# A change to a kernel

A Trainium2 kernel in raw Bass. Each change is traced through the code before it is run; then its result is given, and at the end why.

## The inputs

From the reference program:

~~~python
kernel_name = 'mk_xattn_ffn_d2_seqx_r8_94d4c2'
~~~

The reference program's inputs, by name, type and shape:

~~~text
x: float32 [4, 256, 256]
ctx_2048: float32 [4, 256, 256]
mask_BxSxS2_ff0: float32 [4, 256, 256]
L0_ffn_w_gate_up: float32 [2048, 256]
L0_ffn_w_proj: float32 [256, 1024]
L1_xattn_wq: float32 [256, 256]
L1_xattn_bq: float32 [256]
L1_xattn_wk: float32 [256, 256]
L1_xattn_bk: float32 [256]
L1_xattn_wv: float32 [256, 256]
L1_xattn_bv: float32 [256]
L1_xattn_wo: float32 [256, 256]
L1_xattn_bo: float32 [256]
L1_ffn_ln_w: float32 [256]
L1_ffn_ff_ln_w: float32 [256]
L1_ffn_wq: float32 [256, 2048]
L1_ffn_wk: float32 [256, 512]
L1_ffn_wv: float32 [256, 512]
L1_ffn_wo: float32 [2048, 256]
L1_ffn_wg: float32 [256, 16]
L1_ffn_w1: float32 [16, 256, 256]
L1_ffn_w3: float32 [16, 256, 256]
L1_ffn_w2: float32 [16, 256, 256]
~~~

## The kernel

This version passes the check below. Parts that the changes do not touch are left out, as marked.

~~~python
import concourse.bass as bass
from concourse import mybir
from contextlib import ExitStack
F32 = mybir.dt.float32
F16 = mybir.dt.float16
BF16 = mybir.dt.bfloat16
I32 = mybir.dt.int32
U16 = mybir.dt.uint16
ALU = mybir.AluOpType
ACT = mybir.ActivationFunctionType
AX = mybir.AxisListType
P = 128
B, S, D = 4, 256, 256
TOKENS = B * S
T = TOKENS // P
KB = D // P
TB = S // P
CHUNK = 512
# ... lines 19 to 34 left out
SLOT = 32
XG = XH * SLOT // P
XU = XG * TB
NH, NG, HD = 32, 8, 64
GH = NH // NG
AU = NG * TB
QF = NH * HD
OB = QF // P
NE = 16
TOP_K = 4
WS = 64.0
NEG = -1e30
ARENA = 38912
TILES = NE + TOKENS * TOP_K // P
SLOT0 = 14336
EW = 3 * KB * D
HROW = 2 * D + 2 * NE
YROWS = TOKENS * TOP_K + 1 + TILES * P
GROUP_AT = (TOKENS * 2 + 1, TOKENS * 3 + 1, TOKENS, 0)
# ... lines 54 to 59 stand in the diff
        def sb(name, shape, dt):
            return top.enter_context(nc.sbuf_tensor(name, shape, dt))
        def sem(name):
            return top.enter_context(nc.semaphore(name))
        x = sb("x", [P, T, D], F32)
        xn = sb("xn", [P, T, D], F32)
        work = sb("work", [P, T, D], F32)
        work2 = sb("work2", [P, T, D], F32)
        xt_hi = sb("xt_hi", [P, KB, TOKENS], F16)
        xt_lo = sb("xt_lo", [P, KB, TOKENS], F16)
        ct_hi = sb("ct_hi", [P, B, KB, S], F16)
        ct_lo = sb("ct_lo", [P, B, KB, S], F16)
        ident = sb("ident", [P, P], F32)
        ident_bf = sb("ident_bf", [P, P], BF16)
        ident_h = sb("ident_h", [P, P], F16)
        group_ones = sb("group_ones", [P, P], BF16)
        causal = sb("causal", [P, P], BF16)
# ... lines 77 to 110 left out
        def carver(at, end):
            def carve(shape, dt):
                nonlocal at
                size = 1
                for n in shape:
                    size *= n
                words = size * (4 if dt in (F32, I32) else 2) // 4
                assert at + words <= end, (at, words, end)
                v = arena[:, at:at + words]
                at += words
                if dt != F32:
                    v = v.bitcast(dt)
                names = "abcd"[:len(shape)]
                if len(shape) > 1:
                    v = v.rearrange(f"p ({' '.join(names)}) -> p {' '.join(names)}",
                                    **{n: s for n, s in zip(names, shape)})
                return v
            return carve
# ... lines 129 to 161 left out
        wo_hi = carver(14336, 16384)([OB, D], F16)
        wo_lo = carver(9216, 11264)([OB, D], F16)
        ckv = carver(20480, 22528)
        wkv_hi = ckv([2, KB, NG * HD], F16)
        wkv_lo = ckv([2, KB, NG * HD], F16)
# ... lines 167 to 177 left out
        c2 = carver(28672, 37888)
        masked = c2([2, 4, S], F32)
        xp = c2([2, 4, S], F32)
        xpt = c2([2, TB, 4 * P], F32)
        xnm = c2([4, 4], F32)
        mask = carver(35072, 37120)([B, TB, S], F32)
# ... lines 184 to 205 stand in the diff
        slot_ids = route[:, 0:64].bitcast(F16)
        tile_ids = route[:, 64:88].bitcast(F16)
        first_base = route[:, 97:113]
# ... lines 209 to 222 left out
        order = c6([T * NE], F32)
# ... lines 224 to 228 left out
        place = c6([T * NE], F32)
# ... lines 230 to 237 left out
        index = c6([TILES], I32)
# ... lines 239 to 254 left out
        ps = top.enter_context(nc.psum_tensor("ps", [P, 8, 512], F32))[:, :, :]
        ps_h = ps.bitcast(F16)
# ... lines 257 to 338 left out
        proj = sem("proj")
        rope_parts = sem("rope_parts")
        roped = sem("roped")
        tok_hi = sem("tok_hi")
        tok_split = sem("tok_split")
        kb_zeroed = sem("kb_zeroed")
        v_ready = sem("v_ready")
        tok_transposed = sem("tok_transposed")
        qt_act = sem("qt_act")
        qt_vec = sem("qt_vec")
        a_scores = sem("a_scores")
        a_max = sem("a_max")
        a_exp = sem("a_exp")
        a_pt_trans = sem("a_pt_trans")
        a_pt = sem("a_pt")
        a_pt2 = sem("a_pt2")
        a_o = sem("a_o")
        a_rec = sem("a_rec")
        a_o_read = sem("a_o_read")
        a_norm = sem("a_norm")
        ot_hi_ready = sem("ot_hi_ready")
        wo_out = sem("wo_out")
        x4_added = sem("x4_added")
# ... lines 362 to 394 left out
        y_store = nc.dram_tensor("y_store", (YROWS, D), F32, kind="Internal").ap()
# ... lines 396 to 399 left out
        FW_LAG = 2
        def bank_like(bank, dst):
# ... lines 402 to 411 stand in the diff
                return [(st, a["wq"].rearrange("(k p) h -> k p h", p=P)[i])]
            if i == 2:
                halves = st.rearrange("p (w k h) -> p w k h", w=2, k=KB)
                return [(halves[:, j, :, :], a[n].rearrange("(k p) h -> p k h", p=P)) for j, n in enumerate(("wk", "wv"))]
            o = (i - 3) * (OB // 2)
            return [(st.rearrange("p (o d) -> p o d", d=D),
                     a["wo"].rearrange("(o p) d -> p o d", p=P)[:, o:o + OB // 2, :])]
# ... lines 419 to 425 left out
        def stage_wait(eng, i):
            eng.wait_ge(stage_loaded[i % 2], 16 * sum(FW_DMAS[i % 2:i + 1:2]))
        def load_expert(sp, a, e):
            dst = e_raw[e % 2].rearrange("p (k w h) -> p k w h", k=KB, w=3)
            for j, name in enumerate(("w1", "w3", "w2")):
                src = a[name].rearrange("e (k p) h -> e p k h", p=P)[e]
                sp.dma_start(dst[:, :, j, :], src).then_inc(stage_loaded[e % 2], 16)
# ... lines 433 to 437 left out
        def hidden_weights(slot, half, k):
            at = half * EW + k * 3 * D
            return w_exp[:, slot, at:at + 2 * D]
        def down_weights(slot, half, k):
            at = half * EW + k * 3 * D + 2 * D
            return w_exp[:, slot, at:at + D]
        @block.sync
        def _(sp):
# ... lines 446 to 516 left out
        def _(pool):
# ... lines 518 to 570 left out
            def cross_k_lo(b):
                for g in range(XG):
# ... lines 573 to 576 left out
                    nc.gpsimd.tensor_tensor(kl[:, g, :], ky[:, g, :], kh[:, g, :], ALU.subtract).then_inc(xk_ready, 1)
            pool.wait_ge(xw_loaded, 80)
            nc.gpsimd.tensor_scalar(mask, mask, -1.0, 1.0, ALU.mult, ALU.mult).then_inc(mask_negated, 1)
            def cut_expert(e):
                raw, cut = e_raw[e % 2], e_cut[e % 2]
                pool.wait_ge(stage_loaded[e % 2], 16 * sum(FW_DMAS[e % 2::2]) + 48 * (e // 2 + 1))
                if e >= 2:
                    pool.wait_ge(e_kept[e % 2], 16 * (e // 2))
                for dst in (cut[:, 0:EW], raw):
                    parts = dst.rearrange("p (k c) -> p k c", k=KB)
                    src = raw.rearrange("p (k c) -> p k c", k=KB)
# ... lines 588 to 592 left out
                nc.gpsimd.tensor_tensor(cut[:, EW:2 * EW], raw, cut[:, 0:EW], ALU.subtract).then_inc(e_cut_ready, 1)
# ... lines 594 to 609 left out
            link(nc.gpsimd.tensor_tensor(shifted[:, :], shifted[:, :], meanvar[:, :, 1], ALU.mult))
            link(nc.gpsimd.tensor_scalar(shifted[:, :], shifted[:, :], LN_EPS, 0.0, ALU.add, ALU.add))
# ... lines 612 to 642 stand in the diff
                .then_inc(trash_made, 1)
            for c in range(2):
                ts = slice(c * TC, (c + 1) * TC)
                pool.wait_ge(h_hi_made, c + 1)
                nc.gpsimd.tensor_tensor(hrow[:, ts, D:2 * D], work[:, ts, :], hrow[:, ts, 0:D], ALU.subtract)\
# ... lines 648 to 667 left out
        def _(act):
            for i in range(PIECES):
                act.wait_ge(w0_loaded[i], 16)
                nc.scalar.activation(w_abs[:, i, :], w32[:, i, :], ACT.Abs).then_inc(w0_cast, 1)
                nc.scalar.activation(w_bf[:, i, :], w32[:, i, :], ACT.Copy).then_inc(w0_cast, 1)
            def group_means(i):
                act.wait_ge(w0_sums, i + 1)
                nc.scalar.activation(w_sc[:, i // 4, (i % 4) * 512:(i % 4) * 512 + 512], ps[:, 4 + i % 4, :],
                                     ACT.Copy, scale=1.0 / 64).then_inc(w0_scale, 1)
# ... lines 677 to 684 left out
            for k in range(KB):
                act.wait_ge(q_transposed, k + 1)
                nc.scalar.activation(q_t[:, k, :], ps_bf[:, k, :], ACT.Copy).then_inc(qt_ready, 1)
            nc.scalar.activation(ct_hi[:, :, :, :], ctx32, ACT.Copy, scale=WS).then_inc(ct_hi_ready, 1)
            act.wait_ge(fp8_scale_set, 1)
            for t in range(T):
                act.wait_ge(fp8_product, t + 1)
                for m in range(2):
                    nc.scalar.activation(work[:, t, m * P:(m + 1) * P], ps[:, (t % 4) * 2, m * P:(m + 1) * P],
                                         ACT.Copy, scale=fp8_scale[:, t, 0, m:m + 1]).then_inc(fp8_first, 1)
# ... lines 695 to 719 left out
            for i, dst in enumerate((xwq_hi[:, 0, :], xwq_hi[:, 1, :], xwo_hi[:, :, :])):
                act.wait_ge(x8w_transposed, i + 1)
                nc.scalar.activation(dst, bank_like(4 + i, dst), ACT.Copy, scale=WS).then_inc(xw_hi_ready, 1)
            act.wait_ge(const_loaded, CONSTS)
            nc.scalar.activation(wg_hi[:, :, :], wg[:, :, :], ACT.Copy, scale=WS).then_inc(xw_hi_ready, 1)
            split_hi(1, None)
            act.wait_ge(bq4_ready, 1)
            def cross_hi(b, dst, bank, projected, bias, scale, signal):
                for g in range(XG):
                    act.wait_ge(projected, b * XG + g // 2 * 2 + 2)
                    nc.scalar.activation(dst[:, g, :], ps[:, bank + g // 2, (g % 2) * S:(g % 2) * S + S], ACT.Identity,
                                         bias=bias[:, g:g + 1], scale=scale).then_inc(signal, 1)
            def cross_q(b):
                cross_hi(b, qh, 0, xq_proj, bq4, -0.25 / WS, xq_h)
            def cross_k(b):
                cross_hi(b, kh, 2, xk_proj, bk, 1.0 / (WS * WS), xk_h)
                for g in range(2, XG):
                    nc.scalar.activation(ky[:, g, :], ps[:, 3, (g % 2) * S:(g % 2) * S + S], ACT.Identity,
                                         bias=bk[:, g:g + 1], scale=1.0 / (WS * WS)).then_inc(xk_y2, 1)
            def exponentials(b, i):
                n = b * XU + i
                act.wait_ge(x_masked, n + 1)
                if i >= 2 or not isinstance(b, int) or b:
                    act.wait_ge(x_pt_trans, n - 1)
                for h in range(4):
                    nc.scalar.activation(xp[:, i % 2, h, :], masked[:, i % 2, h, :], ACT.Exp,
                                         bias=xnm[:, i % 4, h:h + 1], scale=-1.0).then_inc(x_exp, 1)
            def cross_attend(b, more):
                def pt_second(u):
                    n = b * XU + u
                    act.wait_ge(x_pt_trans, n + 1)
                    if u >= 2:
                        act.wait_ge(x_o, n - 1)
                    nc.scalar.activation(xpt[:, u % 2, 1, :], ps[:, 5, :], ACT.Copy).then_inc(x_pt2, 1)
# ... lines 754 to 773 left out
            exponentials(0, 0)
            exponentials(0, 1)
            with act.Fori(0, B - 1) as b:
                cross_attend(b, True)
# ... lines 778 to 842 stand in the diff
            act.wait_ge(src_ready, 5)
            row_hi(0)
# ... lines 845 to 847 left out
            nc.scalar.activation(expw, expw, ACT.Exp).then_inc(logits_exp, 1)
            def turned_in(i):
# ... lines 850 to 852 left out
                nc.scalar.activation(xg[:, i % 2, :, :].rearrange("p k q -> p (k q)"), ps_h[:, i % 2, 0:2 * KB * P],
                                     ACT.Copy).then_inc(xg_ready, 1)
            def turned_act(i):
# ... lines 856 to 858 left out
                nc.scalar.activation(act_t[:, i % 2, :, :].rearrange("p k q -> p (k q)"), ps_h[:, 4 + i % 2, 0:2 * KB * P],
                                     ACT.Copy).then_inc(act_t_ready, 1)
            turned_in(0)
            for i in range(TILES):
# ... lines 863 to 872 left out
                nc.scalar.activation(act_hi[:, i % 2, :], ps[:, 2 + i % 2, 0:D], ACT.Copy).then_inc(m_act_hi, 1)
            turned_act(TILES - 1)
        @block.vector
        def _(vec):
# ... lines 877 to 882 left out
            def stat(t, src):
                nc.vector.bn_stats(stats[:, t, :], src[:, t, :]).then_inc(stat_made, 1)
# ... lines 885 to 1112 left out
            def cross_attend(b, more):
# ... lines 1114 to 1131 left out
                for t in range(TB):
                    vec.wait_ge(x_turned_back, b * TB + t + 1)
                    o = ps[:, 4 + t, :].rearrange("p (h d) -> p h d", d=SLOT)
                    nc.vector.reciprocal(xrec[:, t, :].unsqueeze(2), o[:, :, XD:XD + 1]).then_inc(x_rec, 1)
# ... lines 1136 to 1152 left out
            for t in range(T):
# ... lines 1154 to 1156 left out
                if t:
                    vec.wait_ge(xo_added, t)
                    stat(t - 1, x)
            vec.wait_ge(xo_added, T)
            stat(T - 1, x)
            vec.wait_ge(e_cut_ready, NE)
            for i in range(2):
                vec.wait_ge(e_kept[i], 16 * NE // 2)
# ... lines 1165 to 1179 stand in the diff
                                        sin[:, t, 0:half].unsqueeze(1).broadcast_to([P, 8, half]), ALU.mult)
# ... lines 1181 to 1251 stand in the diff
            nc.vector.tensor_tensor(x[:, T - TB:T, :], x[:, T - TB:T, :], xn[:, T - TB:T, :], ALU.add)
            split_lo(4, ff_ln_w)
# ... lines 1254 to 1283 left out
            nc.vector.tensor_tensor(hrow[:, :, 2 * D:].bitcast(F32), by_token(expw),
                                    wsum.unsqueeze(2).broadcast_to(tokens), ALU.mult).then_inc(h_rows, 1)
            vec.wait_ge(counted, 1)
            before = ps[:, 5, 0:T * NE]
# ... lines 1288 to 1376 left out
        def _(pe):
# ... lines 1378 to 1470 left out
            def products(dst, pairs):
                n = 0
                for (ah, al), (bh, bl) in pairs:
                    for l, r in ((ah, bh), (ah, bl), (al, bh)):
                        last = mm(dst, l, r, start=(n == 0), stop=(n == 3 * len(pairs) - 1))
                        n += 1
                return last
# ... lines 1478 to 1574 left out
            for t in range(T):
                rows = slice(t * P, (t + 1) * P)
                if t >= 4:
                    pe.wait_ge(xo_added, t - 3)
                products(ps[:, 4 + t % 4, 0:D],
                         [((xt_hi[:, k, rows], xt_lo[:, k, rows]), (xwo_hi[:, k, :], xwo_lo[:, k, :]))
                          for k in range(KB)]).then_inc(xo_out, 1)
            pe.wait_ge(xo_added, T)
# ... lines 1583 to 1698 stand in the diff
            for t in range(T):
                rows = slice(t * P, (t + 1) * P)
                last = products(ps[:, 4, t * NE:(t + 1) * NE],
                                [((xt_hi[:, k, rows], xt_lo[:, k, rows]), (wg_hi[:, k, :], wg_lo[:, k, :]))
# ... lines 1703 to 1804 left out
    half = HD // 2
# ... lines 1806 to 1841 left out
~~~

## The check

Each version is built for the chip and then run in the instruction-level simulator with its race detector on. The run must end, and the outputs must be finite and agree with the reference within bounds. A version can fail by a data race, a semaphore race, a deadlock, NaN or inf, wrong values, a read of memory that it has not written, or a refusal by the build. The simulator fills memory that was never written with NaN and refuses most reads of bytes that still belong to an earlier tile. The race detector takes semaphore waits and drains, with what follows from them, as order. Queue order serves between TensorE's matmuls and transposes, except in the row-tile case below; on another engine it does not order a compute instruction's write after an earlier compute instruction's read, whatever the distance. It also counts as data races, when nothing orders them, two engines on one PSUM bank and 32-partition quadrant, reads included; two matmuls from different row tiles of one tiling mode into one bank and quadrant; and two Pool instructions in which different Q7 cores both read or both write the same 16 partitions, the cores being counted from each operand's start partition. A wait on an engine's compute instruction covers its earlier compute instructions. Most reads of SBUF or PSUM bytes last written under another tensor's name are refused, padding included.

## Change 1, to the kernel above

~~~diff
--- before.py
+++ after.py
@@ -54,6 +54,40 @@
 GBUF = 8
 AHEAD = 7
 YBUF = 4
+UNITS = B * AU
+KEY, VAL = 0, 5
+def in_place_order():
+    first = [(KEY, 0), (KEY, 1), (1, 0), (1, 1), (VAL, 0), (VAL, 1), (2, 0), (2, 1)]
+    order = [(0, c, t, -1) for c, t in first]
+    own = [(3, 0), (3, 1), (4, 0), (4, 1)]
+    following = [(KEY, 0), (KEY, 1), (VAL, 0), (VAL, 1), (1, 0), (1, 1), (2, 0), (2, 1)]
+    at = [0, 1, 2, 4, 5, 6, 8, 9, 10, 12, 13, 14]
+    for b in range(B):
+        groups = [(b, c, t) for c, t in own] + [(b + 1, c, t) for c, t in following if b + 1 < B]
+        order += [g + (b * AU + u,) for g, u in zip(groups, at)]
+    return order
+SIDE = in_place_order()
+SIDE_BANK = [(7, 6, 5, 2, 1, 0, 7, 6)[n] if n < 8 else 7 for n in range(len(SIDE))]
+ROPES = [n for n, g in enumerate(SIDE) if g[1] != VAL]
+VALS = [n for n, g in enumerate(SIDE) if g[1] == VAL]
+QS = [n for n, g in enumerate(SIDE) if g[1] not in (KEY, VAL)]
+QRING = 4
+def turns_in_order():
+    order = [(0, 0, -1, 4, "act"), (0, 1, -1, 3, "vec"), (1, 0, -1, 4, "act"), (1, 1, -1, 3, "vec"),
+             (2, 0, -1, 4, "act"), (3, 0, -1, 3, "vec")]
+    at = {(3, 0): 2, (3, 1): 3, (4, 0): 5, (4, 1): 7, (1, 0): 13, (1, 1): 14, (2, 0): 15, (2, 1): 17}
+    keys = {(0, 0): 8, (0, 1): 9, (1, 0): 10, (1, 1): 11}
+    later = []
+    for n, (b, c, t, _) in enumerate(SIDE):
+        if n < 4 or c == VAL:
+            continue
+        if c == KEY:
+            later += [(n, h, (b - 1) * AU + keys[t, h]) for h in range(2)]
+        else:
+            later.append((n, 0, t if n < 8 else (b - 1 if c < 3 else b) * AU + at[c, t]))
+    later.sort(key=lambda r: r[2])
+    return order + [(n, h, u, 4, "act" if u % 2 else "vec") for n, h, u in later]
+TURNS = turns_in_order()
 def build(nc, a, out):
     top = ExitStack()
     with top:
@@ -184,22 +218,21 @@
         xrec = c2([TB, XH], F32)
         c3 = carver(0, 9216)
         qt = c3([NH, S], F16)
-        kat = c3([NG, S], F16)
-        ot_hi, ot_lo = ([c3([OB, P], F16) for _ in range(TB)] for _ in range(2))
+        kat = [c3([NG, S], F16) for _ in range(2)]
+        kbt = [c3([NG, S], F16) for _ in range(2)]
+        ot_hi = c3([4, 2, P], F16)
+        ot_lo = c3([4, 2, P], F16)
         c4 = carver(11264, 14336)
-        kbt = c4([NG, S], F16)
-        ap_ = [c4([GH, S], F32), c4([GH, S], F32)]
+        ap_ = [c4([GH, S], F32) for _ in range(3)]
         c5 = carver(28672, 37888)
-        ap_.append(c5([GH, S], F32))
         yb = c5([2, 512], F32)
         yr = c5([2, 512], F32)
-        q2 = [c5([NH, 2, HD], F16),
-              work2[:, :, :].rearrange("p t d -> p (t d)").bitcast(F16).rearrange("p (h m d) -> p h m d", m=2, d=HD)]
+        q2 = c5([QRING, 8, 2, HD], F16)
         apt = c5([2, TB, GH * P], F32)
         ka, kb2 = ([c5([NG, 2, HD], F16), t[:, 0:2, :, :].rearrange("p b k n -> p (b k n)")
                     .rearrange("p (g m d) -> p g m d", m=2, d=HD)] for t in (ct_hi, ct_lo))
         anm, asum, arec = (tiny[:, i * 16:(i + 1) * 16].rearrange("p (u h) -> p u h", u=4) for i in range(3))
-        av = carver(37888, 38912)([TB, NG * HD], F32)
+        av = [carver(37888, 38912)([TB, NG * HD], F32), c5([TB, NG * HD], F32)]
         e_raw = [t[:, 0:EW // D, :].rearrange("p t d -> p (t d)") for t in (xn, work2)]
         e_cut = [carver(11264 + i * EW, 11264 + i * EW + EW)([2 * EW], F16) for i in range(2)]
         w_exp = carver(SLOT0, ARENA)([NE, 2 * EW], F16)
@@ -402,10 +435,39 @@
             if len(dst.shape) == 2:
                 return ps[:, bank, :]
             return ps[:, bank, :].rearrange("p (k d) -> p k d", k=KB)
-        def turn_bank(n):
-            return (6, 7, 0, 1, 2, 3, 4, 5, 6, 7, 2, 3)[n]
         def heads_bank(bank):
             return ps_h[:, bank, :].rearrange("p (h q) -> p h q", q=P)
+        def ropes_to(n):
+            return sum(m <= n for m in ROPES)
+        def vals_to(n):
+            return sum(m <= n for m in VALS)
+        def turn_of(n, half=0):
+            return [(m, h) for m, h, *_ in TURNS].index((n, half))
+        def read_out(r):
+            who = TURNS[r][4]
+            return (qt_act if who == "act" else qt_vec), sum(x[4] == who for x in TURNS[:r + 1])
+        def turn_target(r):
+            n, half = TURNS[r][:2]
+            b, c, t, _ = SIDE[n]
+            rows = slice(t * P, (t + 1) * P)
+            if c == KEY:
+                return (kbt if half else kat)[b % 2][:, :, rows]
+            return qt[:, c * 8 - 8:c * 8, rows]
+        def turns_at(u):
+            return [r for r, x in enumerate(TURNS) if x[2] == u]
+        def sides_at(u):
+            return [n for n, x in enumerate(SIDE) if x[3] == u]
+        def scores_of(u):
+            if u % TB:
+                return ps[:, 1:3, :].rearrange("p m (h l) -> p m h l", l=S)
+            return ps[:, 0:1, :].rearrange("p m (h l) -> p m h l", l=P)
+        def head_scores(u, h):
+            L = (u % TB + 1) * P
+            if u % TB:
+                return ps[:, 1 + h // 2, (h % 2) * S:(h % 2) * S + L]
+            return ps[:, 0, h * P:h * P + L]
+        def half_heads(n):
+            return q2[:, QS.index(n) % QRING, :, :, :]
         def stage_parts(a, i):
             st = stage[:, i % 2, :]
             if i < 2:
@@ -612,31 +674,35 @@
             nc.gpsimd.tensor_tensor(rstd2[:, :], shifted[:, :], half_neg[:, :], ALU.pow).then_inc(rstd_ready, 1)
             for t in range(TB):
                 nc.gpsimd.memset(kb2[t][:, :, 1, :], 0.0).then_inc(kb_zeroed, 1)
-            def token_lo(b):
-                for t in range(TB):
-                    for c in range(5):
-                        n = t * 5 + c
-                        pool.wait_ge(tok_hi, b * 10 + n + 1)
-                        y = yb[:, n % 2, :].rearrange("p (h d) -> p h d", d=HD)
-                        if c:
-                            q = q2[t][:, c * 8 - 8:c * 8, :, :]
-                            nc.gpsimd.tensor_tensor(q[:, :, 1, :], y, q[:, :, 0, :], ALU.subtract).then_inc(tok_split, 1)
-                        else:
-                            nc.gpsimd.tensor_tensor(kb2[t][:, :, 0, :], y, ka[t][:, :, 0, :], ALU.subtract)\
-                                .then_inc(tok_split, 1)
-            def attend(b, more):
-                for u in range(AU):
-                    L = (u % 2 + 1) * P
-                    pool.wait_ge(a_rec, b * AU + u + 1)
-                    p = ap_[u % 3][:, :, 0:L]
-                    nc.gpsimd.tensor_tensor(p, p, arec[:, u % 4, :].unsqueeze(2).broadcast_to([P, GH, L]), ALU.mult)\
-                        .then_inc(a_norm, 1)
-                if more:
-                    token_lo(b + 1)
-            token_lo(0)
-            with pool.Fori(0, B - 1) as b:
-                attend(b, True)
-            attend(B - 1, False)
+            def token_lo(n):
+                b, c, t, _ = SIDE[n]
+                m = ROPES.index(n)
+                pool.wait_ge(tok_hi, m + 1)
+                y = yb[:, m % 2, :].rearrange("p (h d) -> p h d", d=HD)
+                lo, hi = (kb2[t], ka[t]) if c == KEY else (half_heads(n), half_heads(n))
+                nc.gpsimd.tensor_tensor(lo[:, :, 0 if c == KEY else 1, :], y, hi[:, :, 0, :], ALU.subtract)\
+                    .then_inc(tok_split, 1)
+            def rope_sum(n):
+                m = ROPES.index(n)
+                pool.wait_ge(rope_parts, m + 1)
+                nc.gpsimd.tensor_tensor(yb[:, m % 2, :], yb[:, m % 2, :], yr[:, m % 2, :], ALU.add).then_inc(roped, 1)
+            def normalise(u):
+                L = (u % TB + 1) * P
+                pool.wait_ge(a_rec, u + 1)
+                p = ap_[u % 3][:, :, 0:L]
+                nc.gpsimd.tensor_tensor(p, p, arec[:, u % 4, :].unsqueeze(2).broadcast_to([P, GH, L]), ALU.mult)\
+                    .then_inc(a_norm, 1)
+            for n in sides_at(-1):
+                if n in ROPES:
+                    token_lo(n)
+            for i in range(UNITS + 1):
+                before = [n for n in sides_at(i - 1) if n in ROPES] if i else []
+                for n in before:
+                    rope_sum(n)
+                if i:
+                    normalise(i - 1)
+                for n in before:
+                    token_lo(n)
             root_rms(5)
             pool.wait_ge(src_ready, 5)
             nc.gpsimd.iota(trash_ids, pattern=[[P, TILES]], base=2 * TOKENS + 1, channel_multiplier=1)\
@@ -778,65 +844,67 @@
             cross_attend(B - 1, False)
             split_hi(2, None)
             split_hi(3, ln_w)
-            def token_hi(b, n):
-                t, c = n // 6, n % 6
-                if c == 5:
-                    act.wait_ge(proj, b * 12 + n + 1)
-                    nc.scalar.activation(av[:, t, :], ps[:, c, :], ACT.Copy, scale=1.0 / WS).then_inc(v_ready, 1)
+            def token_hi(n):
+                b, c, t, _ = SIDE[n]
+                if c == VAL:
+                    act.wait_ge(proj, n + 1)
+                    nc.scalar.activation(av[b % 2][:, t, :], ps[:, SIDE_BANK[n], :], ACT.Copy, scale=1.0 / WS)\
+                        .then_inc(v_ready, 1)
                     return
-                m = t * 5 + c
-                act.wait_ge(roped, b * 10 + m + 1)
+                m = ROPES.index(n)
                 y = yb[:, m % 2, :].rearrange("p (h d) -> p h d", d=HD)
-                if c:
-                    last = nc.scalar.activation(q2[t][:, c * 8 - 8:c * 8, 0, :], y, ACT.Copy)
+                if c == KEY:
+                    if b:
+                        act.wait_ge(tok_transposed, turn_of(SIDE.index([g for g in SIDE if g[:3] == (b - 1, c, t)][0]), 1) + 1)
+                    act.wait_ge(roped, m + 1)
+                    nc.scalar.activation(ka[t][:, :, :, :], y.unsqueeze(2).broadcast_to([P, NG, 2, HD]), ACT.Copy)\
+                        .then_inc(tok_hi, 1)
                 else:
-                    last = nc.scalar.activation(ka[t][:, :, :, :], y.unsqueeze(2).broadcast_to([P, NG, 2, HD]), ACT.Copy)
-                last.then_inc(tok_hi, 1)
-            def turned_tokens(b):
-                for n in (0, 3, 6, 9):
-                    t, i = n // 6, n % 6
-                    act.wait_ge(tok_transposed, b * 12 + n + 1)
-                    dst = qt[:, i * 8 - 16:i * 8 - 8, t * P:(t + 1) * P] if i else kat[:, :, t * P:(t + 1) * P]
-                    nc.scalar.activation(dst, heads_bank(turn_bank(n)), ACT.Copy).then_inc(qt_act, 1)
-            def attend(b, more):
-                def pt_second(u):
-                    act.wait_ge(a_pt_trans, b * AU + u + 1)
-                    if u >= 2:
-                        act.wait_ge(a_o, b * AU + u - 1)
-                    nc.scalar.activation(apt[:, u % 2, 1, :], ps[:, 5, :], ACT.Copy).then_inc(a_pt2, 1)
-                def output_hi(u):
-                    act.wait_ge(a_o, b * AU + u + 1)
-                    g, t = u // TB, u % TB
-                    nc.scalar.activation(ot_hi[t][:, g * 2:g * 2 + 2, :].rearrange("p o q -> p (o q)"),
-                                         ps[:, 6 + u % 2, 0:2 * P], ACT.Copy).then_inc(ot_hi_ready, 1)
-                for i in range(AU + 5):
-                    if i >= 5:
-                        output_hi(i - 5)
-                    if 3 <= i < AU + 3 and i % 2 == 0:
-                        pt_second(i - 3)
-                    if i < AU:
-                        n = b * AU + i
-                        L = (i % 2 + 1) * P
-                        act.wait_ge(a_max, n + 1)
-                        if i >= 3:
-                            act.wait_ge(a_pt_trans, n - 2)
-                        for h in range(GH):
-                            nc.scalar.activation(ap_[i % 3][:, h, 0:L],
-                                                 ps[:, (i % 2) * 2 + h // 2, (h % 2) * S:(h % 2) * S + L],
-                                                 ACT.Exp, bias=anm[:, i % 4, h:h + 1],
-                                                 accum_out=asum[:, i % 4, h:h + 1]).then_inc(a_exp, 1)
-                    if more and AU + 1 <= i < AU + 3:
-                        token_hi(b + 1, i - AU - 1)
-                if more:
-                    for n in range(2, 12):
-                        token_hi(b + 1, n)
-                    turned_tokens(b + 1)
-            for n in range(12):
-                token_hi(0, n)
-            turned_tokens(0)
-            with act.Fori(0, B - 1) as b:
-                attend(b, True)
-            attend(B - 1, False)
+                    if QS.index(n) >= QRING:
+                        act.wait_ge(tok_transposed, turn_of(QS[QS.index(n) - QRING]) + 1)
+                    act.wait_ge(roped, m + 1)
+                    nc.scalar.activation(half_heads(n)[:, :, 0, :], y, ACT.Copy).then_inc(tok_hi, 1)
+            def turned_tokens(r):
+                act.wait_ge(tok_transposed, r + 1)
+                nc.scalar.activation(turn_target(r), heads_bank(TURNS[r][3]), ACT.Copy).then_inc(qt_act, 1)
+            def pt_second(u):
+                act.wait_ge(a_pt_trans, u + 1)
+                if u >= 2:
+                    act.wait_ge(a_o, u - 1)
+                nc.scalar.activation(apt[:, u % 2, 1, :], ps[:, 4, :], ACT.Copy).then_inc(a_pt2, 1)
+            def output_hi(u):
+                act.wait_ge(a_o, u + 1)
+                if u >= 4:
+                    act.wait_ge(wo_out, u - 3)
+                nc.scalar.activation(ot_hi[:, u % 4, :, :].rearrange("p o q -> p (o q)"), ps[:, 5, 0:2 * P], ACT.Copy)\
+                    .then_inc(ot_hi_ready, 1)
+            def exponentials(u):
+                L = (u % TB + 1) * P
+                act.wait_ge(a_max, u + 1)
+                if u >= 3:
+                    act.wait_ge(a_pt_trans, u - 2)
+                for h in range(GH):
+                    nc.scalar.activation(ap_[u % 3][:, h, 0:L], head_scores(u, h), ACT.Exp, bias=anm[:, u % 4, h:h + 1],
+                                         accum_out=asum[:, u % 4, h:h + 1]).then_inc(a_exp, 1)
+            for n in sides_at(-1)[:6]:
+                token_hi(n)
+            for r in turns_at(-1):
+                if TURNS[r][4] == "act":
+                    turned_tokens(r)
+            for n in sides_at(-1)[6:]:
+                token_hi(n)
+            for i in range(UNITS + 3):
+                if i >= 3:
+                    output_hi(i - 3)
+                if 2 <= i < UNITS + 2 and i % 2:
+                    pt_second(i - 2)
+                for n in sides_at(i - 1) if i else []:
+                    token_hi(n)
+                for r in turns_at(i - 1) if i else []:
+                    if TURNS[r][4] == "act":
+                        turned_tokens(r)
+                if i < UNITS:
+                    exponentials(i)
             def row_hi(c):
                 ts = slice(c * TC, (c + 1) * TC)
                 nc.scalar.activation(hrow[:, ts, 0:D], work[:, ts, :], ACT.Copy).then_inc(h_hi_made, 1)
@@ -1165,15 +1233,15 @@
             layernorm(3)
             rms_scale(4)
             split_lo(3, ln_w)
-            def rope(b, n):
-                t, c = n // 5, n % 5
-                bank = c
-                vec.wait_ge(proj, b * 12 + t * 6 + c + 1)
-                if n >= 2 or not isinstance(b, int):
-                    vec.wait_ge(tok_split, b * 10 + n - 1)
+            def rope(n):
+                b, c, t, _ = SIDE[n]
+                m = ROPES.index(n)
+                vec.wait_ge(proj, n + 1)
+                if m >= 2:
+                    vec.wait_ge(tok_split, m - 1)
                 hv = "p (h d) -> p h d"
-                src = ps[:, bank, :].rearrange(hv, d=HD)
-                y, r = yb[:, n % 2, :].rearrange(hv, d=HD), yr[:, n % 2, :].rearrange(hv, d=HD)
+                src = ps[:, SIDE_BANK[n], :].rearrange(hv, d=HD)
+                y, r = yb[:, m % 2, :].rearrange(hv, d=HD), yr[:, m % 2, :].rearrange(hv, d=HD)
                 half = HD // 2
                 nc.vector.tensor_tensor(y, src, cos[:, t, :].unsqueeze(1).broadcast_to([P, 8, HD]), ALU.mult)
                 nc.vector.tensor_tensor(r[:, :, 0:half], src[:, :, half:HD],
@@ -1181,71 +1249,67 @@
                 nc.vector.tensor_tensor(r[:, :, half:HD], src[:, :, 0:half],
                                         sin[:, t, half:HD].unsqueeze(1).broadcast_to([P, 8, half]), ALU.mult)\
                     .then_inc(rope_parts, 1)
-                vec.wait_ge(rope_parts, b * 10 + n + 1)
-                nc.vector.tensor_tensor(yb[:, n % 2, :], yb[:, n % 2, :], yr[:, n % 2, :], ALU.add).then_inc(roped, 1)
-            def score_max(b, i):
-                n = b * AU + i
-                L = (i % 2 + 1) * P
-                sp_ = (i % 2) * 2
-                vec.wait_ge(a_scores, n + 1)
-                scores = ps[:, sp_:sp_ + 2, :].rearrange("p m (h l) -> p m h l", l=S)[:, :, :, 0:L]
-                nc.vector.tensor_reduce(anm[:, i % 4, :].rearrange("p (m h) -> p m h", m=2), scores,
+            def rope_whole(n):
+                rope(n)
+                m = ROPES.index(n)
+                vec.wait_ge(rope_parts, m + 1)
+                nc.vector.tensor_tensor(yb[:, m % 2, :], yb[:, m % 2, :], yr[:, m % 2, :], ALU.add).then_inc(roped, 1)
+            def turned_tokens(r):
+                vec.wait_ge(tok_transposed, r + 1)
+                nc.vector.tensor_copy(turn_target(r), heads_bank(TURNS[r][3])).then_inc(qt_vec, 1)
+            def score_max(u):
+                L = (u % TB + 1) * P
+                vec.wait_ge(a_scores, u + 1)
+                scores = scores_of(u)[:, :, :, 0:L]
+                nc.vector.tensor_reduce(anm[:, u % 4, :].rearrange("p (m h) -> p m h", m=u % TB + 1), scores,
                                         AX.X, ALU.max, negate=True).then_inc(a_max, 1)
-            def turned_tokens(b):
-                for n in (1, 2, 4, 5, 7, 8, 10, 11):
-                    if n == 10:
-                        score_max(b, 0)
-                    t, i = n // 6, n % 6
-                    vec.wait_ge(tok_transposed, b * 12 + n + 1)
-                    dst = qt[:, i * 8 - 16:i * 8 - 8, t * P:(t + 1) * P] if i > 1 else kbt[:, :, t * P:(t + 1) * P]
-                    nc.vector.tensor_copy(dst, heads_bank(turn_bank(n))).then_inc(qt_vec, 1)
-            def attend(b, more):
-                for i in range(AU + 5):
-                    if 1 <= i < AU:
-                        score_max(b, i)
-                    if 3 <= i < AU + 3:
-                        u = i - 3
-                        n = b * AU + u
-                        vec.wait_ge(a_pt_trans, n + 1)
-                        if u >= 2:
-                            vec.wait_ge(a_o, n - 1)
-                        nc.vector.tensor_copy(apt[:, u % 2, 0, :], ps[:, 4, :]).then_inc(a_pt, 1)
-                    if 1 <= i <= AU:
-                        u = i - 1
-                        vec.wait_ge(a_exp, GH * (b * AU + u + 1))
-                        nc.vector.reciprocal(arec[:, u % 4, :], asum[:, u % 4, :]).then_inc(a_rec, 1)
-                    if i >= 5:
-                        u = i - 5
-                        n, g, t = b * AU + u, u // TB, u % TB
-                        vec.wait_ge(ot_hi_ready, n + 1)
-                        nc.vector.tensor_tensor(ot_lo[t][:, g * 2:g * 2 + 2, :].rearrange("p o q -> p (o q)"),
-                                                ps[:, 6 + u % 2, 0:2 * P],
-                                                ot_hi[t][:, g * 2:g * 2 + 2, :].rearrange("p o q -> p (o q)"),
-                                                ALU.subtract).then_inc(a_o_read, 1)
-                    if more and AU + 1 <= i < AU + 3:
-                        rope(b + 1, i - AU - 1)
-                if more:
-                    for n in range(2, 5):
-                        rope(b + 1, n)
-                else:
+            def pt_first(u):
+                vec.wait_ge(a_pt_trans, u + 1)
+                if u >= 2:
+                    vec.wait_ge(a_o, u - 1)
+                nc.vector.tensor_copy(apt[:, u % 2, 0, :], ps[:, 3, :]).then_inc(a_pt, 1)
+            def row_reciprocal(u):
+                vec.wait_ge(a_exp, GH * (u + 1))
+                nc.vector.reciprocal(arec[:, u % 4, :], asum[:, u % 4, :]).then_inc(a_rec, 1)
+            def output_lo(u):
+                vec.wait_ge(ot_hi_ready, u + 1)
+                nc.vector.tensor_tensor(ot_lo[:, u % 4, :, :].rearrange("p o q -> p (o q)"), ps[:, 5, 0:2 * P],
+                                        ot_hi[:, u % 4, :, :].rearrange("p o q -> p (o q)"), ALU.subtract)\
+                    .then_inc(a_o_read, 1)
+            def add_attention(b):
+                vec.wait_ge(wo_out, (b + 1) * AU)
+                for t in range(TB):
+                    nc.vector.scalar_tensor_tensor(xn[:, b * TB + t, :], ps[:, 6, t * D:(t + 1) * D], 1.0 / WS,
+                                                   xn[:, b * TB + t, :], ALU.mult, ALU.add).then_inc(x4_added, 1)
+                vec.wait_ge(x4_added, (b + 1) * TB)
+                for t in range(TB):
+                    stat(b * TB + t, xn)
+            for n in sides_at(-1):
+                if n in ROPES:
+                    rope_whole(n)
+            for r in turns_at(-1):
+                if TURNS[r][4] == "vec":
+                    turned_tokens(r)
+            for i in range(UNITS + 3):
+                if 2 <= i < UNITS + 2:
+                    pt_first(i - 2)
+                if 1 <= i <= UNITS:
+                    row_reciprocal(i - 1)
+                if i >= 3:
+                    output_lo(i - 3)
+                if i < UNITS:
+                    score_max(i)
+                if i > AU and i % AU == 3:
+                    add_attention(i // AU - 1)
+                for r in turns_at(i):
+                    if TURNS[r][4] == "vec":
+                        turned_tokens(r)
+                for n in sides_at(i):
+                    if n in ROPES:
+                        rope(n)
+                if i == UNITS:
                     nc.vector.tensor_tensor(x[:, 0:T - TB, :], x[:, 0:T - TB, :], xn[:, 0:T - TB, :], ALU.add)
-                for t in range(TB):
-                    vec.wait_ge(wo_out, b * TB + t + 1)
-                    nc.vector.scalar_tensor_tensor(xn[:, b * TB + t, :], ps[:, 6 + t, 0:D], 1.0 / WS, xn[:, b * TB + t, :],
-                                                   ALU.mult, ALU.add).then_inc(x4_added, 1)
-                    vec.wait_ge(x4_added, b * TB + t + 1)
-                    stat(b * TB + t, xn)
-                    if more:
-                        for n in range(5 + 2 * t, 7 + 3 * t):
-                            rope(b + 1, n)
-                if more:
-                    turned_tokens(b + 1)
-            for n in range(10):
-                rope(0, n)
-            turned_tokens(0)
-            with vec.Fori(0, B - 1) as b:
-                attend(b, True)
-            attend(B - 1, False)
+            add_attention(B - 1)
             vec.wait_ge(x4_added, T)
             aggregate(4)
             rms_scale(5)
@@ -1583,116 +1647,121 @@
             transpose_tokens(3, work)
             pe.wait_ge(xt_ready, 16)
             pe.wait_ge(fw_ready, FW)
-            def project(b, n):
-                t, c = n // 6, n % 6
-                if n >= 6:
-                    if c < 5:
-                        pe.wait_ge(rope_parts, b * 10 + c + 1)
-                    else:
-                        pe.wait_ge(v_ready, b * TB + 1)
-                if 1 <= c < 5:
+            def project(n):
+                b, c, t, _ = SIDE[n]
+                past = [m for m in range(n) if SIDE_BANK[m] == SIDE_BANK[n]]
+                if past and SIDE[past[-1]][1] == VAL:
+                    pe.wait_ge(v_ready, vals_to(past[-1]))
+                elif past:
+                    pe.wait_ge(rope_parts, ropes_to(past[-1]))
+                if c in (KEY, VAL):
+                    w = [(wkv_hi[:, c // 5, k, :], wkv_lo[:, c // 5, k, :]) for k in range(KB)]
+                else:
                     w = [(wq_hi[:, k, (c - 1) * 512:c * 512], wq_lo[:, k, (c - 1) * 512:c * 512]) for k in range(KB)]
-                else:
-                    w = [(wkv_hi[:, c // 5, k, :], wkv_lo[:, c // 5, k, :]) for k in range(KB)]
-                rows = bass.ds((b * TB + t) * P, P) if not isinstance(b, int) else slice((b * TB + t) * P, (b * TB + t + 1) * P)
-                products(ps[:, c, :], [((xt_hi[:, k, rows], xt_lo[:, k, rows]), w[k]) for k in range(KB)])\
+                rows = slice((b * TB + t) * P, (b * TB + t + 1) * P)
+                products(ps[:, SIDE_BANK[n], :], [((xt_hi[:, k, rows], xt_lo[:, k, rows]), w[k]) for k in range(KB)])\
                     .then_inc(proj, 1)
-            def a_score(b, u):
-                n, g, t = b * AU + u, u // TB, u % TB
+            def turn_tokens(r):
+                n, half, _, bank, _ = TURNS[r]
+                b, c, t, _ = SIDE[n]
+                pe.wait_ge(tok_split, ropes_to(n))
+                past = [q for q in range(r) if TURNS[q][3] == bank]
+                if past:
+                    pe.wait_ge(*read_out(past[-1]))
+                if TURNS[r][2] > 2:
+                    pe.wait_ge(a_pt2, (TURNS[r][2] - 1) // 2)
+                for h in range(8):
+                    src = (kb2 if half else ka)[t][:, h, :, :] if c == KEY else half_heads(n)[:, h, :, :]
+                    last = nc.tensor.transpose(ps_h[:, bank, h * P:(h + 1) * P], src.rearrange("p m d -> p (m d)"),
+                                               ident_h[:, :])
+                last.then_inc(tok_transposed, 1)
+            def place(b, c, t):
+                return [g[:3] for g in SIDE].index((b, c, t))
+            def a_score(u):
+                b, g, t = u // AU, u % AU // TB, u % TB
                 L = (t + 1) * P
+                if u < 2:
+                    pe.wait_ge(v_ready, 2)
                 if u >= 2:
-                    pe.wait_ge(a_exp, GH * (n - 1))
+                    pe.wait_ge(a_exp, GH * (u - 1))
+                if g == 0:
+                    for half in range(2):
+                        pe.wait_ge(*read_out(turn_of(place(b, KEY, t), half)))
+                if g % 2 == 0:
+                    pe.wait_ge(*read_out(turn_of(place(b, 1 + g // 2, t))))
                 for h in range(GH):
                     q = qt[:, g * GH + h, t * P:(t + 1) * P]
-                    bank, at = (u % 2) * 2 + h // 2, (h % 2) * S
-                    mm(ps[:, bank, at:at + L], q, kat[:, g, 0:L], start=True, stop=False)
-                    mm(ps[:, bank, at + t * P:at + L], ident_bf[:, :], causal[:, :], start=False, stop=False)
-                    last = mm(ps[:, bank, at:at + L], q, kbt[:, g, 0:L], start=False, stop=True)
+                    dst = head_scores(u, h)
+                    mm(dst, q, kat[b % 2][:, g, 0:L], start=True, stop=False)
+                    mm(dst[:, t * P:L], ident_bf[:, :], causal[:, :], start=False, stop=False)
+                    last = mm(dst, q, kbt[b % 2][:, g, 0:L], start=False, stop=True)
                 last.then_inc(a_scores, 1)
-            def turn_tokens(b):
-                for n in range(12):
-                    t, i = n // 6, n % 6
-                    if i == 0:
-                        pe.wait_ge(tok_split, b * 10 + 5 * t + 5)
-                    if 2 <= n < 7:
-                        pe.wait_ge(rope_parts, b * 10 + n + 4)
-                    elif n == 7:
-                        pe.wait_ge(v_ready, b * TB + TB)
-                    elif n == 8:
-                        pe.wait_ge(qt_act, b * 4 + 1)
-                        pe.wait_ge(qt_vec, b * 8 + 1)
-                    elif n == 10:
-                        pe.wait_ge(qt_act, b * 4 + 2)
-                        pe.wait_ge(qt_vec, b * 8 + 4)
-                        a_score(b, 0)
-                    for h in range(8):
-                        src = q2[t][:, (i - 2) * 8 + h, :, :] if i >= 2 else (kb2 if i else ka)[t][:, h, :, :]
-                        last = nc.tensor.transpose(ps_h[:, turn_bank(n), h * P:(h + 1) * P],
-                                                   src.rearrange("p m d -> p (m d)"), ident_h[:, :])
-                    last.then_inc(tok_transposed, 1)
-            def attend(b, more):
-                pe.wait_ge(qt_act, b * 4 + 4)
-                pe.wait_ge(qt_vec, b * 8 + 8)
-                def a_turn(u):
-                    n, t = b * AU + u, u % TB
-                    pe.wait_ge(a_norm, n + 1)
-                    if u:
-                        pe.wait_ge(a_pt, n)
-                    if t and u > 1:
-                        pe.wait_ge(a_pt2, b * (AU // 2) + u // 2)
+            def a_turn(u):
+                t = u % TB
+                pe.wait_ge(a_norm, u + 1)
+                if u:
+                    pe.wait_ge(a_pt, u)
+                if t:
+                    if u > 1:
+                        pe.wait_ge(a_pt2, u // 2)
+                    past = [r for r in range(len(TURNS)) if TURNS[r][3] == 4 and TURNS[r][2] < u + 2]
+                    pe.wait_ge(*read_out(past[-1]))
+                for k in range(t + 1):
+                    for h in range(GH):
+                        last = nc.tensor.transpose(ps[:, 3 + k, h * P:(h + 1) * P], ap_[u % 3][:, h, k * P:(k + 1) * P],
+                                                   ident[:, :])
+                last.then_inc(a_pt_trans, 1)
+            def a_values(u):
+                b, g, t = u // AU, u % AU // TB, u % TB
+                if g == 0:
+                    pe.wait_ge(v_ready, b * TB + t + 1)
+                pe.wait_ge(a_pt, u + 1)
+                if t:
+                    pe.wait_ge(a_pt2, u // 2 + 1)
+                if u:
+                    pe.wait_ge(a_o_read, u)
+                for pair in range(GH // 2):
                     for k in range(t + 1):
-                        for h in range(GH):
-                            last = nc.tensor.transpose(ps[:, 4 + k, h * P:(h + 1) * P],
-                                                       ap_[u % 3][:, h, k * P:(k + 1) * P], ident[:, :])
-                    last.then_inc(a_pt_trans, 1)
-                def a_values(u):
-                    n, g, t = b * AU + u, u // TB, u % TB
-                    pe.wait_ge(a_pt, n + 1)
-                    if t:
-                        pe.wait_ge(a_pt2, (n + 1) // 2 if isinstance(b, int) else b * (AU // 2) + u // 2 + 1)
-                    if u >= 2:
-                        pe.wait_ge(a_o_read, n - 1)
-                    for pair in range(GH // 2):
-                        for k in range(t + 1):
-                            for half in range(2):
-                                h = pair * 2 + half
-                                last = mm(ps[half * HD:(half + 1) * HD, 6 + u % 2, pair * P:(pair + 1) * P],
-                                          av[:, k, g * HD:(g + 1) * HD], apt[:, u % 2, k, h * P:(h + 1) * P],
-                                          start=(k == 0), stop=(k == t))
-                    last.then_inc(a_o, 1)
-                for i in range(AU + 4):
-                    if 1 <= i < AU:
-                        a_score(b, i)
-                    if 3 <= i < AU + 3:
-                        a_turn(i - 3)
-                    if i >= 4:
-                        a_values(i - 4)
-                    if more and AU <= i < AU + 2:
-                        pe.wait_ge(a_exp, GH * ((b + 1) * AU - 1 + i - AU))
-                        project(b + 1, (i - AU) * 2)
-                        project(b + 1, (i - AU) * 2 + 1)
-                    if more and i == AU + 3:
-                        project(b + 1, 4)
-                        project(b + 1, 5)
-                pe.wait_ge(a_o_read, (b + 1) * AU)
-                for t in range(TB):
-                    if more and t:
-                        project(b + 1, 6)
-                        project(b + 1, 7)
-                    products(ps[:, 6 + t, 0:D], [((ot_hi[t][:, o, :], ot_lo[t][:, o, :]), (wo_hi[:, o, :], wo_lo[:, o, :]))
-                                                 for o in range(OB)]).then_inc(wo_out, 1)
-                if more:
-                    for n in range(8, 12):
-                        project(b + 1, n)
-                    pe.wait_ge(x4_added, (b + 1) * TB)
-                    turn_tokens(b + 1)
-            for n in range(12):
-                project(0, n)
+                        for half in range(2):
+                            h = pair * 2 + half
+                            last = mm(ps[half * HD:(half + 1) * HD, 5, pair * P:(pair + 1) * P],
+                                      av[b % 2][:, k, g * HD:(g + 1) * HD], apt[:, u % 2, k, h * P:(h + 1) * P],
+                                      start=(k == 0), stop=(k == t))
+                last.then_inc(a_o, 1)
+            def out_projection(u):
+                b, g, t = u // AU, u % AU // TB, u % TB
+                pe.wait_ge(a_o_read, u + 1)
+                if u % AU == 0 and b:
+                    pe.wait_ge(x4_added, b * TB)
+                for o in range(2):
+                    hi, lo = ot_hi[:, u % 4, o, :], ot_lo[:, u % 4, o, :]
+                    for l, r in ((hi, wo_hi), (hi, wo_lo), (lo, wo_hi)):
+                        first = u % AU == 0 and o == 0 and l is hi and r is wo_hi
+                        final = u % AU == AU - 1 and o == 1 and l is lo
+                        last = mm(ps[:, 6, t * D:(t + 1) * D], l, r[:, g * 2 + o, :], start=first, stop=final)
+                last.then_inc(wo_out, 1)
+            for n in sides_at(-1):
+                project(n)
             pe.wait_ge(kb_zeroed, TB)
-            turn_tokens(0)
-            with pe.Fori(0, B - 1) as b:
-                attend(b, True)
-            attend(B - 1, False)
+            for r in turns_at(-1):
+                turn_tokens(r)
+            for i in range(UNITS + 3):
+                if 2 <= i < UNITS + 2:
+                    a_turn(i - 2)
+                if i < UNITS:
+                    a_score(i)
+                if i % 2 == 0:
+                    for r in turns_at(i):
+                        turn_tokens(r)
+                for n in sides_at(i):
+                    project(n)
+                if i % 2:
+                    for r in turns_at(i):
+                        turn_tokens(r)
+                if 2 <= i < UNITS + 2:
+                    a_values(i - 2)
+                if i >= 3:
+                    out_projection(i - 3)
             pe.wait_ge(x4_added, T)
             transpose_tokens(4, work)
             pe.wait_ge(xt_ready, 20)
~~~

### Trace

1. Hunks in order.
   - Module tables SIDE, SIDE_BANK, ROPES, VALS, QS, TURNS.
   - Arena: two `kat`, two `kbt`, `ot_hi`/`ot_lo` as rings of 4, three `ap_` in c4, `q2` ring of 4, two `av`.
   - Helpers for counts and banks.
   - Pool: `rope_sum`, `normalise`, `token_lo`, unrolled.
   - ACT: `token_hi`, `turned_tokens`, `exponentials`, `pt_second`, `output_hi`.
   - Vector: ropes, maxima, copies, `add_attention`.
   - TensorE: scores in bank 0 or 1-2, turns in 3/4, values in 5, output projection accumulated in 6, projections in 7.

2. Tables. AU = 16, UNITS = 64. In batch 0, projections (3,0),(3,1),(4,0),(4,1) fall at units 0,1,2,4. The next batch follows: keys 5,6, values 8,9, (1,0),(1,1) 10,12, (2,0),(2,1) 13,14. Turns fall at 2,3,5,7, keys 8-11, then 13,14,15,17; units 0 and 1 turn n = 6, 7. No unit holds two turns. Odd ones go to ACT, even to Vector. The filter `if b + 1 < B` cuts the last batch to four groups.

3. Space, in words. c3: 4096 + 2048 + 2048 + 512 + 512 = 9216, its exact end. c4: 3 × 1024 = 3072, ending at 14336. c5: 1024 + 1024 + 2048 + 2048 + 1024 + 1024 = 8192, ending at 36864, under 37888. The carver asserts hold. `ka[1]` and `kb2[1]` take 1024 F16 from `ct_hi`/`ct_lo`, as before.

4. Prologue. `project(6)` reuses bank 7 after `rope_parts` 1, `project(7)` bank 6 after 2. Vector's sixth rope waits `tok_split` 4, met by ACT's first four token_hi and Pool. ACT then reads turns 0, 2, 4. TensorE's turn 3 waits `qt_vec` 1, which Vector gives after its six ropes, needing only `tok_hi` 4. ACT holds n = 6, 7 back until after its turns, and turn 5 needs only `tok_split` 4 and `qt_vec` 2. No cycle.

5. Is `roped` a semaphore race, with Vector giving 1-6 and Pool 7 on? Pool's seventh follows `pool.wait_ge(rope_parts, 7)`, and that Vector instruction comes after the sixth `roped` add. A wait on an engine's compute instruction covers its earlier compute instructions. Ordered.

6. Can yb/yr be overwritten early? `rope` m waits `tok_split` m-1, so token_lo of m-2 is done, which waited `tok_hi`, which waited `roped`. All readers of the slot are behind it. Pool's own read after its `rope_sum` write is reached through `tok_hi` as well.

7. q2 ring. QS index 4 (n = 8) waits for turn_of(2)+1 = 5; index 7 at unit 4 waits for the turn at unit 1; index 11 at 14 waits for the turn at 7; index 15 at unit 20 waits for the turn at 17. Each is issued earlier. Keys wait for the half-1 turn of the previous batch, covering both `ka` and `kb2`.

8. Bank 4 is shared by odd a_turns and side turns. At unit 3, a_turn(1) waits for the reader of the turn at 2; the turn then waits `a_pt2` (3-1)//2 = 1, the read of a_turn(1). At unit 8 it waits 3, covering a_turn(5), the last odd one, as a_turn(6) uses bank 3 only. At unit 9 it waits 4, for a_turn(7). The earlier turn's reader is also waited for. Bank 3 at a_turn(0) last held turn 5; `a_norm` 1 descends from Vector's reciprocal, issued after that copy.

9. Other banks. a_score(0) enters bank 0 and a_score(1) banks 1-2 after `v_ready` 2 and, for n = 3, through `tok_split` 4. From u = 2 on `a_exp` GH*(u-1) frees the same-parity bank, ACT having waited for `a_max`. Bank 5: `a_o_read` u before a_values(u); Vector's read waits `ot_hi_ready`, so ACT and Vector never meet. Bank 7: n = 15 waits `v_ready` 3, n = 16 waits 4, ropes wait `rope_parts`.

10. Bits in even score units: four heads of 128 columns share bank 0. Each head runs start, mask, stop before the next start, and the Trainium skill's page on PSUM says a start clears bits, not data. Earlier heads keep their sums. `scores_of` gives m = 1, h = 4, matching the anm view.

11. Bank 6 holds two groups, t = 0 and t = 1. Only u%16 == 0, o == 0, hi by wo_hi has start. It clears the whole bank over all four quadrants, so u%16 == 1 overwrites columns 256-511 and later ones add. This is the PSUM page's idiom of one first_mm with disjoint columns. The t = 0 half gets no stop; by the same page the flag has no observable effect on hardware. Row block g*2+o matches head g*4+2*pair+half.

12. Bank 6 across batches: out_projection(16), at step 19, waits `x4_added` 2. Vector at i = 19 runs `add_attention(0)` on `wo_out` 16, given at TensorE step 18. Its earlier work in i = 19 needs a_scores 20 and a_pt_trans 18, both issued before that wait. The last batch is the call after the loop, on 64. At i = 64 the x addition reads tiles 0-5, finished at i = 51 and waited for.

13. Small rings. ap_[u%3] waits `a_pt_trans` u-2. apt waits `a_o` u-1. ot_hi[u%4] waits `wo_out` u-3. arec[u%4]: exponentials(u) waited for a_turn(u-3), which waited `a_norm` u-2. anm and asum are held by `a_exp` and `a_max`. kat, kbt and av of batch b+1 fill the other copy, last read in batch b-1. qt for c = 2, t = 1 is rewritten at 17, last read at 7, with `tok_transposed` behind that read.

14. Readiness of operands. u = 4, 5 use turns 0, 1; u = 8 uses the turn at 2; u = 12, 13 use 5, 7; u = 16 uses keys at 8, 9 and c1 at 13; u = 17 uses 10, 11, 14; u = 21 uses 17, issued at step 17. Both key halves are waited for at g = 0.

15. Deadlock in the steady state. TensorE's turn at 14 needs (1,1), projected at 12: Pool step 13 needs reciprocal(12) from Vector step 13 and `tok_hi` from ACT step 13, whose earlier waits reach `a_o` 11 (step 12) and a_turn(11) (step 13). At step 9 `project(15)` needs ACT's value copy, after pt_second(7), whose a_turn opened TensorE's step. a_values(u) needs output_lo(u-1), and pt_first(u) before it reads this step's a_turn. Every wait points back. The tail runs to 66, giving output 63.

16. Left out: the sync engine's loads into the expert slots, and whether they wait on `wo_out`, whose total went from 8 to 64. Also `def place` inside the TensorE function hides the outer tensor `place`; no printed TensorE line uses that tensor. Neither yields a fault on the printed lines.

17. Weighing: no printed line fails. The riskiest new access is the bank 4 transpose between a_turns, closed by `pe.wait_ge(a_pt2, (TURNS[r][2] - 1) // 2)` with the `read_out` waits. Next is the shared bank 6 accumulation, closed by the single start and `x4_added`. The forecast is a pass, with the omitted waits as the remaining doubt.

Verdict before the run: it passes the check (chance of passing: 82 in 100).

### Result

The version passed the check. It also gave the right result on a Trainium2 chip.

## Why change 1 passed

A near version deadlocked:

~~~text
DeadlockException: Deadlock detected!
simulate(): machine quiescent with 58 timeline(s) still parked — deadlock:
  core 0 I-1718: parked on SemWait { wait: SyncWait { sync_type: semaphore, id: 196, ant_name: Some("a_pt_trans"), wait_mode: sem_ge_imm, wait_value: Some(2), wait_reg: None }, receive_overhead_ns: 8 }
  core 0 I-176: parked on SemWait { wait: SyncWait { sync_type: semaphore, id: 183, ant_name: Some("proj"), wait_mode: sem_ge_imm, wait_value: Some(48), wait_reg: None }, receive_overhead_ns: 0 }
[cut]
~~~

From that version to this one:

~~~diff
--- before.py
+++ after.py
@@ -76,6 +76,6 @@
     order = [(0, 0, -1, 4, "act"), (0, 1, -1, 3, "vec"), (1, 0, -1, 4, "act"), (1, 1, -1, 3, "vec"),
              (2, 0, -1, 4, "act"), (3, 0, -1, 3, "vec")]
-    at = {(2, 0): 0, (2, 1): 1, (3, 0): 2, (3, 1): 3, (4, 0): 4, (4, 1): 6, (1, 0): 12, (1, 1): 14}
-    keys = {(0, 0): 7, (0, 1): 8, (1, 0): 9, (1, 1): 10}
+    at = {(3, 0): 2, (3, 1): 3, (4, 0): 5, (4, 1): 7, (1, 0): 13, (1, 1): 14, (2, 0): 15, (2, 1): 17}
+    keys = {(0, 0): 8, (0, 1): 9, (1, 0): 10, (1, 1): 11}
     later = []
     for n, (b, c, t, _) in enumerate(SIDE):
@@ -85,7 +85,7 @@
             later += [(n, h, (b - 1) * AU + keys[t, h]) for h in range(2)]
         else:
-            later.append((n, 0, (b - 1 if c == 1 else b) * AU + at[c, t]))
+            later.append((n, 0, t if n < 8 else (b - 1 if c < 3 else b) * AU + at[c, t]))
     later.sort(key=lambda r: r[2])
-    return order + [(n, h, u, 4, "vec" if u % 2 else "act") for n, h, u in later]
+    return order + [(n, h, u, 4, "act" if u % 2 else "vec") for n, h, u in later]
 TURNS = turns_in_order()
 def build(nc, a, out):
@@ -1302,10 +1302,10 @@
                 if i > AU and i % AU == 3:
                     add_attention(i // AU - 1)
+                for r in turns_at(i):
+                    if TURNS[r][4] == "vec":
+                        turned_tokens(r)
                 for n in sides_at(i):
                     if n in ROPES:
                         rope(n)
-                for r in turns_at(i):
-                    if TURNS[r][4] == "vec":
-                        turned_tokens(r)
                 if i == UNITS:
                     nc.vector.tensor_tensor(x[:, 0:T - TB, :], x[:, 0:T - TB, :], xn[:, 0:T - TB, :], ALU.add)
@@ -1751,8 +1751,12 @@
                 if i < UNITS:
                     a_score(i)
+                if i % 2 == 0:
+                    for r in turns_at(i):
+                        turn_tokens(r)
                 for n in sides_at(i):
                     project(n)
-                for r in turns_at(i):
-                    turn_tokens(r)
+                if i % 2:
+                    for r in turns_at(i):
+                        turn_tokens(r)
                 if 2 <= i < UNITS + 2:
                     a_values(i - 2)
~~~

The version could most easily have broken at bank 4, which the odd `a_turn`s and the side turns share. `a_turn(1)`, at TensorE step 3, waits for the reader of the last bank 4 turn with `TURNS[r][2] < u + 2`, which is the turn at unit 2. It signals `a_pt_trans` 2 only afterwards.

In the near version `"vec" if u % 2 else "act"` gave that turn to ACT. At `i == 3` ACT issues `pt_second(1)`, which waits `a_pt_trans` 2, before `turned_tokens` for `turns_at(i - 1)`. TensorE then waits for `qt_act`, while ACT waits for TensorE. The message's `a_pt_trans` wait of 2 fits this. It names no engine: the parked instruction may belong to ACT's `pt_second(1)` or to Vector's `pt_first(1)`, which waits for the same count. The `proj` wait of 48, the full length of `SIDE`, is likely a later consequence.

The passing line `"act" if u % 2 else "vec"` lets Vector read the unit 2 turn at `i == 2`, before its own `pt_first(1)`. Odd turns are read by ACT at an even `i`, where `pt_second` does not run. The rule, that ACT's queue cannot pass its parked wait, agrees with the Trainium skill's page on PSUM, which calls the ScalarE and VectorE queues strict FIFO. Whether the other hunks alone would deadlock is not run.

The trace in hindsight. The forecast was right. Step 8 decided it: it found the wait of `a_turn(1)` on the reader of the turn at 2. Together with step 2's "Odd ones go to ACT, even to Vector" that is the right place. But step 15 closed the deadlock question with "Every wait points back" and did not test that reader against `pt_second(1)`, the one ordering the near version broke. The recounts agree: 9216 words in c3, 36864 as the end of c5, `a_pt2` 3 and 4 at units 8 and 9, `wo_out` 64 in all. Step 16 rested on left-out lines; the result settles its doubts about the sync engine's loads and the name `place`.

To carry over. When side work shares a PSUM bank with a pipelined stage, check for each turn that the engine reading it out issues that read before its own wait on the stage's next use of the bank. Recheck this by step parity whenever the turn's unit or its reading engine changes.
